# A change to a kernel

A Trainium2 kernel in Tile for eight cores. Each change is traced through the code before it is run; then its result is given, and at the end why.

## The inputs

From the reference program:

~~~python
kernel_name = 'mk_flamingo_gated_d1_seqx_r4_d4fdd2'
~~~

The reference program's inputs, by name, type and shape, before any split over the cores:

~~~text
x: bfloat16 [1, 2048, 256]
ctx_1024: bfloat16 [1, 1601, 256]
g_xattn: bfloat16 [1]
g_ffn: bfloat16 [1]
L0_ffn_gate_w: bfloat16 [256, 8]
L0_ffn_gate_b: bfloat16 [8]
L0_ffn_expert_w: bfloat16 [8, 256, 512]
L0_ffn_expert_b: bfloat16 [8, 512]
L0_ffn_out_w: bfloat16 [512, 256]
L0_ffn_out_b: bfloat16 [256]
~~~

## The kernel

This version passes the check below.

~~~python
import contextlib
from concourse import bass, mybir
from concourse.libnrt import PhysicalAddress
from concourse.replica_groups import get_dma_mask_from_physical, logical_to_physical_core_id
F32 = mybir.dt.float32
F16 = mybir.dt.float16
BF16 = mybir.dt.bfloat16
U32 = mybir.dt.uint32
ACTF = mybir.ActivationFunctionType
ALU = mybir.AluOpType
AX = mybir.AxisListType
ENG = mybir.EngineType
J = 13
LAST = 1601 - 12 * 128
CH = [(0, 5), (5, 9), (9, 13)]
PAIRS = [(0,), (1, 2), (3, 4), (5, 6), (7, 8), (9, 10), (11, 12)]
EPS = 1e-5
FIRST = [4, 1]
def input_shard_spec():
    ax = ("core_a", "core_b", "hbm")
    return {
        "x": (None, ax, None),
        "L0_ffn_expert_w": (ax, None, None),
    }
def kernel(tc, ins, outs):
    nc = tc.nc
    x, ctx = ins["x"], ins["ctx_1024"]
    out = outs[0]
    es = contextlib.ExitStack()
    with es:
        sb = es.enter_context(tc.sbuf_pool(name="sb", bufs=1))
        ps = es.enter_context(tc.psum_pool(name="ps", bufs=1))
        V, G, A_, P, SP = nc.vector, nc.gpsimd, nc.scalar, nc.tensor, nc.sync
        def S(shape, dt, name):
            return sb.tile(shape, dt, name=name)
        def PT(shape, dt):
            return ps.tile(shape, dt, name="pt", tag="t", bufs=2)
        def PS():
            return ps.tile([128, 2, 256], F32, name="pc", tag="s", bufs=3)
        def PW():
            return ps.tile([128, 2, 256], F32, name="pw", tag="w", bufs=1)
        xs = S([128, 2, 272], BF16, "xs")
        E = S([128, J, 272], BF16, "E")
        ew = S([128, 2, 512], BF16, "ew")
        ow = S([128, 4, 256], BF16, "ow")
        gw = S([128, 2, 8], BF16, "gw")
        gbb = S([128, 8], BF16, "gbb")
        eb = S([8, 512], BF16, "eb")
        ob = S([8, 256], BF16, "ob")
        gx = S([128, 1], BF16, "gx")
        gf = S([128, 1], BF16, "gf")
        ET = S([128, J, 2, 128], BF16, "ET")
        Wall = [S([128, 8, 256], BF16, "Wall%d" % c) for c in range(2)]
        Wme = [S([128, 256], BF16, "Wme%d" % c) for c in range(2)]
        stat = [S([128, 2, b - a], F32, "stat%d" % k) for k, (a, b) in enumerate(CH[:2])]
        stats = [S([128, 8, 2, b - a], F32, "stats%d" % k) for k, (a, b) in enumerate(CH[:2])]
        nl = CH[2][1] - CH[2][0]
        m2 = S([128, nl], F32, "m2")
        m2s = S([128, 8, nl], F32, "m2s")
        s2 = S([128, nl], F32, "s2")
        s2s = S([128, 8, nl], F32, "s2s")
        mine = [(stat[0][:, 0, :], stat[0][:, 1, :]), (stat[1][:, 0, :], stat[1][:, 1, :]), (m2[:], s2[:])]
        alls = [(stats[0][:, :, 0, :], stats[0][:, :, 1, :]), (stats[1][:, :, 0, :], stats[1][:, :, 1, :]), (m2s[:], s2s[:])]
        yme = S([128, 2, 256], BF16, "yme")
        yall = [S([128, 8, 256], BF16, "yall%d" % i) for i in range(2)]
        es.enter_context(tc.manual_schedule(engines={ENG.PE, ENG.Activation, ENG.DVE, ENG.Pool}))
        V.memset(E[64:128, 12, 0:256], 0.0)
        SP.dma_start(out=xs[:, :, 0:256], in_=x[0, :, :].rearrange("(p i) d -> p i d", i=2))
        for a, b in ((0, 4), (4, 8), (8, 12)):
            SP.dma_start(out=E[:, a:b, 0:256], in_=ctx[0, a * 128:b * 128, :].rearrange("(j p) d -> p j d", p=128))
        SP.dma_start(out=gf[:], in_=ins["g_ffn"][:].unsqueeze(0).to_broadcast([128, 1]))
        SP.dma_start(out=gx[:], in_=ins["g_xattn"][:].unsqueeze(0).to_broadcast([128, 1]))
        SP.dma_start(out=E[0:LAST, 12, 0:256], in_=ctx[0, 1536:1601, :])
        SP.dma_start(out=gw[:], in_=ins["L0_ffn_gate_w"][:, :].rearrange("(c p) e -> p c e", p=128))
        SP.dma_start(out=ew[:], in_=ins["L0_ffn_expert_w"][0, :, :].rearrange("(c p) h -> p c h", p=128))
        SP.dma_start(out=ow[:], in_=ins["L0_ffn_out_w"][:, :].rearrange("(c p) o -> p c o", p=128))
        SP.dma_start(out=eb[:], in_=ins["L0_ffn_expert_b"][:, :])
        SP.dma_start(out=ob[:], in_=ins["L0_ffn_out_b"][:].unsqueeze(0).to_broadcast([8, 256]))
        SP.dma_start(out=gbb[:], in_=ins["L0_ffn_gate_b"][:].unsqueeze(0).to_broadcast([128, 8]))
        with tc.collective(replica_groups=[list(range(8))],
                           shared_outs=[Wall[0][:], Wall[1][:], stats[0][:], stats[1][:], m2s[:], s2s[:], yall[0][:], yall[1][:]], sems=7) as cc:
            semW, semS0, semS1, semM2, semS2, semY0, semY1 = cc.sems
            px = [ps.tile([128, 512], F32, name="px0", tag="c0", bufs=1)]
            wz = S([128, 512], BF16, "wz")
            V.memset(wz[:], 0.0)
            def warm2(n):
                for _ in range(n):
                    P.matmul(scratch[:].rearrange("p a b -> p (a b)"), wz[:, 0:128], wz[:], start=True, stop=True)
            def warm(n, i=0):
                for _ in range(n):
                    P.matmul(px[i][:], wz[:, 0:128], wz[:], start=True, stop=True)
            mhalf = S([128, 2], F32, "mhalf")
            V.memset(mhalf[:], -0.5)
            tl = S([128, 1], F32, "tl")
            A_.activation(tl[:], mhalf[:, 0:1], ACTF.Exp)
            idb = S([128, 128], BF16, "idb")
            idh = S([128, 128], F16, "idh")
            G.memset(idb[:], 1.0)
            G.affine_select(out=idb[:], in_=idb[:], compare_op=ALU.is_equal, fill=0.0, base=0,
                            pattern=[[-1, 128]], channel_multiplier=1)
            M = S([128, 2, 256], BF16, "M")
            V.memset(M[:], -1.0 / 256.0)
            V.tensor_copy(idh[:], idb[:])
            for c in range(2):
                V.tensor_scalar(M[:, c, c * 128:(c + 1) * 128], idb[:], -1.0 / 256.0, None, ALU.add)
            warm(6)
            st1 = S([128, 2, 6], F32, "st1")
            mv1 = S([128, 2, 2], F32, "mv1")
            ve1 = S([128, 2], F32, "ve1")
            rs1 = S([128, 2], F32, "rs1")
            sd1 = S([128, 2], F32, "sd1")
            xn = S([128, 2, 256], F16, "xn")
            xnT = S([128, 2, 256], F16, "xnT")
            for i in range(2):
                V.bn_stats(st1[:, i, :], xs[:, i, 0:256])
            for i in range(2):
                V.bn_aggr(mv1[:, i, :], st1[:, i, :])
                V.tensor_scalar(ve1[:, i:i + 1], mv1[:, i, 1:2], EPS, None, ALU.add)
                G.tensor_tensor(rs1[:, i:i + 1], ve1[:, i:i + 1], mhalf[:, 0:1], ALU.pow)
            G.tensor_tensor(sd1[:], ve1[:], rs1[:], ALU.mult)
            iop = S([128, 1], F32, "iop")
            G.iota(iop[:], [[1, 1]], base=0, channel_multiplier=1, allow_small_or_imprecise_dtypes=True)
            iok = S([128, 1024], F16, "iok")
            G.iota(iok[:], [[1, 1024]], base=0, channel_multiplier=0, allow_small_or_imprecise_dtypes=True)
            Bp = S([128, 256], F16, "Bp")
            G.memset(Bp[:], 0.0)
            ioe = S([128, 128], F32, "ioe")
            G.iota(ioe[:], [[1, 128]], base=0, channel_multiplier=128, allow_small_or_imprecise_dtypes=True)
            def et(b, eng, tag="t"):
                js = PAIRS[b]
                pt = ps.tile([128, 2, 2, 128], BF16, name={"t": "pt", "s": "pc", "w": "pw"}[tag], tag=tag, bufs={"t": 2, "s": 3, "w": 1}[tag])
                for q, j in enumerate(js):
                    for c in range(2):
                        P.transpose(pt[:, q, c, :], E[:, j, c * 128:(c + 1) * 128], idb[:])
                n = len(js)
                (V.tensor_copy if eng == "v" else A_.copy)(ET[:, js[0]:js[0] + n, :, :], pt[:, 0:n])
            A = S([128, J, 256], F16, "A")
            maxes = {}
            def score(b, between=None):
                js = PAIRS[b]
                n = len(js)
                pc = PS()
                for q, j in enumerate(js):
                    for c in range(2):
                        P.matmul(pc[:, q, :], ET[:, j, c, :], xnT[:, c, :], start=(c == 0), stop=(c == 1))
                j = js[0]
                k = [k for k, (ja, jb) in enumerate(CH) if ja <= j < jb][0]
                o = j - CH[k][0]
                m, ss = mine[k]
                V.tensor_reduce(m[:, o:o + n], pc[:, 0:n, :], AX.X, ALU.max, negate=True)
                for q, j in enumerate(js):
                    A_.activation(A[:, j, :], pc[:, q, :], ACTF.Exp, bias=m[:, o + q:o + q + 1], accum_out=ss[:, o + q:o + q + 1])
                    if between is not None and q == 0:
                        between()
            def share(dst, src, sem, pat):
                inc = cc.remote_dma_broadcast_einops(dst, src, remote_sem=sem, repeat=pat)
                cc.wait_inc(sem, inc, acquire=[dst])
            tgx = S([128, 1], F32, "tgx")
            tgf = S([128, 1], F32, "tgf")
            ptx = [PT([128, 2, 128], F16), ps.tile([128, 2, 128], F16, name="px1", tag="c1", bufs=1)]
            def x_n(i):
                V.tensor_scalar(xn[:, i, :], xs[:, i, 0:256], mv1[:, i, 0:1], rs1[:, i:i + 1], ALU.subtract, ALU.mult)
            def x_T(i):
                for c in range(2):
                    P.transpose(ptx[i][:, c, :], xn[:, i, c * 128:(c + 1) * 128], idh[:])
                V.tensor_copy(xnT[:, :, i * 128:(i + 1) * 128], ptx[i][:])
            et(0, "a", "s")
            et(1, "a", "s")
            x_n(0)
            x_n(1)
            et(2, "a", "s")
            x_T(0)
            et(3, "a")
            x_T(1)
            px.append(ps.tile([128, 512], F32, name="px1", tag="c1", bufs=1))
            et(5, "v", "w")
            et(4, "a")
            score(0)
            A_.activation(tgf[:], gf[:], ACTF.Tanh)
            A_.activation(tgx[:], gx[:], ACTF.Tanh)
            score(1)
            et(6, "v")
            score(2)
            obg = S([8, 256], F32, "obg")
            G.tensor_scalar(obg[:], ob[:], tgf[0:8, :], None, ALU.mult)
            share(stats[0][:], stat[0][:], semS0, "R p k j -> S p R k j")
            score(3)
            ewT = S([128, 2, 4, 128], F16, "ewT")
            pt2 = [ps.tile([128, 4, 128], F32, name="pt", tag="t", bufs=2) for _ in range(2)]
            def ew_T(c):
                for h in range(4):
                    for k in range(2):
                        P.matmul(pt2[c][:, h, :], ew[:, k, h * 128:(h + 1) * 128], M[:, k, c * 128:(c + 1) * 128], start=(k == 0), stop=(k == 1))
            pgc = PW()
            for c in range(2):
                for k in range(2):
                    P.matmul(pgc[:, 0, c * 8:(c + 1) * 8], M[:, k, c * 128:(c + 1) * 128], gw[:, k, :], start=(k == 0), stop=(k == 1))
            for h in range(4):
                P.matmul(pgc[:, 0, 16 + h * 8:24 + h * 8], eb[:, h * 128:(h + 1) * 128], idb[0:8, 0:8], start=True, stop=True)
            gwc = S([128, 2, 8], F16, "gwc")
            V.tensor_copy(gwc[:].rearrange("p c e -> p (c e)"), pgc[:, 0, 0:16])
            ebT = S([128, 4, 8], BF16, "ebT")
            V.tensor_copy(ebT[:].rearrange("p h e -> p (h e)"), pgc[:, 0, 16:48])
            ew_T(0)
            score(4)
            share(stats[1][:], stat[1][:], semS1, "R p k j -> S p R k j")
            def wprime(c):
                pw = PS()
                for h in range(4):
                    P.matmul(pw[:, 0, :], ewT[:, c, h, :], ow[:, h, :], start=(h == 0), stop=(h == 3))
                return pw
            wincs = []
            def wsend(c, pw):
                A_.activation(Wme[c][:], pw[:, 0, :], ACTF.Copy, scale=tgf[:])
                wincs.append(cc.remote_dma_broadcast_einops(Wall[c][:], Wme[c][:], remote_sem=semW, repeat="R p o -> S p R o"))
                if c == 1:
                    cc.wait_inc(semW, sum(wincs), acquire=[Wall[0][:], Wall[1][:]])
            V.tensor_copy(ewT[:, 0], pt2[0][:])
            pg = PW()
            pgv = pg[:].rearrange("p a b -> p (a b)")[:, 0:15 * 8].rearrange("p (j e) -> p j e", e=8)
            A2 = S([128, J, 256], F16, "A2")
            wide = [jb - ja for ja, jb in CH]
            gm = [S([128, n], F32, "gm%d" % k) for k, n in enumerate(wide)]
            df = [S([128, 9, n], F32, "df%d" % k) for k, n in enumerate(wide)]
            ex = [S([128, 9, n], F32, "ex%d" % k) for k, n in enumerate(wide)]
            pr = [S([128, 8, n], F32, "pr%d" % k) for k, n in enumerate(wide)]
            Z = [S([128, n], F32, "Z%d" % k) for k, n in enumerate(wide)]
            rz = [S([128, n], F32, "rz%d" % k) for k, n in enumerate(wide)]
            sc = [S([128, n], F32, "sc%d" % k) for k, n in enumerate(wide)]
            def gmax(k):
                V.tensor_reduce(gm[k][:], alls[k][0].rearrange("p r j -> p j r"), AX.X, ALU.min)
            def diff(k):
                V.tensor_tensor(df[k][:, 0:8, :], gm[k][:].unsqueeze(1).to_broadcast([128, 8, wide[k]]), alls[k][0], ALU.subtract)
                V.tensor_tensor(df[k][:, 8, :], gm[k][:], mine[k][0], ALU.subtract)
            def expo(k):
                A_.activation(ex[k][:], df[k][:], ACTF.Exp)
            def prod(k):
                V.tensor_tensor(pr[k][:], ex[k][:, 0:8, :], alls[k][1], ALU.mult)
            def zsum(k):
                V.tensor_reduce(Z[k][:], pr[k][:].rearrange("p r j -> p j r"), AX.X, ALU.add)
            def recip(k):
                V.reciprocal(rz[k][:], Z[k][:])
            def scale(k):
                V.scalar_tensor_tensor(sc[k][:], rz[k][:], tgx[:], ex[k][:, 8, :], ALU.mult, ALU.mult)
            def a2(j, eng="v"):
                k = [k for k, (ja, jb) in enumerate(CH) if ja <= j < jb][0]
                f = sc[k][:, j - CH[k][0]:j - CH[k][0] + 1]
                if eng == "g":
                    G.tensor_scalar(A2[:, j, :], A[:, j, :], f, None, ALU.mult)
                elif eng == "a":
                    A_.activation(A2[:, j, :], A[:, j, :], ACTF.Copy, scale=f)
                else:
                    V.tensor_scalar(A2[:, j, :], A[:, j, :], f, None, ALU.mult)
            def att(j, i):
                P.matmul(px[i][:, 0:272], A2[:, j, i * 128:(i + 1) * 128], E[:, j, :], start=False, stop=(j == J - 1))
            def early():
                gmax(0)
                diff(0)
                expo(0)
            score(5, early)
            score(6)
            share(m2s[:], m2[:], semM2, "R p j -> S p R j")
            for j in range(J):
                for c in range(2):
                    P.matmul(pgv[:, j, :], ET[:, j, c, :], gwc[:, c, :], start=(c == 0), stop=(c == 1))
            for i in range(2):
                for c in range(2):
                    P.matmul(pgv[:, J + i, :], xnT[:, c, i * 128:(i + 1) * 128], gwc[:, c, :], start=(c == 0), stop=(c == 1))
            pw0 = wprime(0)
            ew_T(1)
            pb = PS()
            for h in range(4):
                P.matmul(pb[0:8, 0, :], ebT[:, h, :], ow[:, h, :], start=(h == 0), stop=(h == 3))
            xg = S([128, 2, 8], F32, "xg")
            prod(0)
            V.tensor_tensor(xg[:], pgv[:, J:J + 2, :], sd1[:].unsqueeze(2).to_broadcast([128, 2, 8]), ALU.mult)
            zsum(0)
            V.tensor_copy(E[:, :, 256:264], pgv[:, 0:J, :])
            G.tensor_copy(xs[:, :, 256:264], xg[:])
            G.tensor_tensor(xs[:, :, 264:272], xg[:], xs[:, :, 256:264], ALU.subtract)
            recip(0)
            V.tensor_tensor(E[:, :, 264:272], pgv[:, 0:J, :], E[:, :, 256:264], ALU.subtract)
            scale(0)
            for i in range(2):
                P.matmul(px[i][:, 0:272], idb[:], xs[:, i, :], start=True, stop=False)
            share(s2s[:], s2[:], semS2, "R p j -> S p R j")
            A_.copy(ewT[:, 1], pt2[1][:])
            gmax(1)
            a2(0)
            a2(3, "g")
            wsend(0, pw0)
            att(0, 0)
            att(0, 1)
            diff(1)
            expo(1)
            pw1 = wprime(1)
            a2(1)
            a2(2)
            a2(4, "a")
            wsend(1, pw1)
            for j in (1, 2):
                att(j, 0)
                att(j, 1)
            for j in (4, 3):
                att(j, 0)
                att(j, 1)
            prod(1)
            gmax(2)
            zsum(1)
            diff(2)
            expo(2)
            recip(1)
            scale(1)
            prod(2)
            a2(5)
            a2(7, "g")
            a2(8, "a")
            zsum(2)
            a2(6)
            recip(2)
            scale(2)
            for j in (5, 6, 8):
                att(j, 0)
                att(j, 1)
            att(7, 0)
            a2(9)
            a2(11, "a")
            a2(10)
            a2(12)
            V.scalar_tensor_tensor(Bp[0:8, :], pb[0:8, 0, :], tgf[0:8, :], obg[:], ALU.mult, ALU.add)
            nf = 9
            for j in (9, 10, 11, 12):
                att(j, 0)
            def T(shape, dt, name):
                return [S(shape, dt, name + str(i)) for i in range(2)]
            xh, xT = T([128, 256], F16, "xh"), T([128, 2, 128], F16, "xT")
            Ys = T([128, 8, 256], F16, "Ys")
            st, mv = S([128, 2, 6], F32, "st2"), S([128, 2, 2], F32, "mv2")
            ve, rs = S([128, 2], F32, "ve2"), S([128, 2], F32, "rs2")
            lsum, lg, mx = T([128, 8], F32, "lsum"), T([128, 8], F32, "lg"), T([128, 8], F32, "mx")
            ix, key, keyh = S([128, 2, 8], U32, "ix"), S([128, 2], F32, "key"), S([128, 2], F16, "keyh")
            dg, mkT = T([128, 8, 128], F16, "dg"), S([128, 2, 128], F16, "mkT")
            keyb = S([128, 128], F16, "keyb")
            mask = S([128, 8, 128], F16, "mask")
            xm = S([128, 2, 8, 128], F16, "xm")
            def to_h(i):
                if i == 0:
                    A_.copy(xh[i][:], px[i][:, 0:256])
                else:
                    A_.activation(xh[i][:], px[i][:, 0:256], ACTF.Copy, scale=rs[:, i:i + 1])
            def to_T(i):
                pt = PT([128, 2, 128], F16)
                for c in range(2):
                    P.transpose(pt[:, c, :], xh[i][:, c * 128:(c + 1) * 128], idh[:])
                A_.copy(xT[i][:], pt[:])
            def multiply(i, q, tag="s"):
                py = {"s": PS, "w": PW, "t": lambda: ps.tile([128, 2, 256], F32, name="pt", tag="t", bufs=2)}[tag]()
                for c in range(2):
                    P.matmul(py[:], xT[i][:, c, :], Wall[c][:, 2 * q:2 * q + 2, :], start=(c == 0), stop=(c == 1))
                return py
            def expert(i, q, tag="s"):
                py = multiply(i, q, tag)
                A_.copy(Ys[i][:, 2 * q:2 * q + 2, :], py[:])
            def pick(i, e, stop=False):
                P.matmul(px[i][:, 0:256], dg[i][:, e, :], Ys[i][:, e, :], start=False, stop=stop, skip_group_check=True)
            def bias(i, stop=False):
                P.matmul(px[i][:, 0:256], mkT[:, i, :], Bp[:], start=False, stop=stop, skip_group_check=True)
            def masks(a, b):
                V.tensor_tensor(mask[:, a:b, :], iok[:, a * 128:b * 128].rearrange("p (e t) -> p e t", t=128),
                                keyb[:].unsqueeze(1).to_broadcast([128, b - a, 128]), ALU.is_equal)
            def masked_x(a, b):
                V.tensor_tensor(xm[:, :, a:b, :], mask[:, a:b, :].unsqueeze(1).to_broadcast([128, 2, b - a, 128]),
                                xT[1][:].unsqueeze(2).to_broadcast([128, 2, b - a, 128]), ALU.mult)
            def masked_expert(e, stop=False):
                for c in range(2):
                    P.matmul(px[1][:, 0:256], xm[:, c, e, :], Wall[c][:, e, :], start=False, stop=(stop and c == 1), skip_group_check=True)
            def finish(i):
                A_.copy(yme[:, i, :], px[i][:, 0:256])
            to_h(0)
            V.bn_stats(st[:, 0, :], px[0][:, 0:256])
            for j in (7, 9, 10, 11, 12):
                att(j, 1)
            to_T(0)
            V.bn_stats(st[:, 1, :], px[1][:, 0:256])
            for i in range(2):
                V.bn_aggr(mv[:, i, :], st[:, i, :])
            V.tensor_scalar(ve[:], mv[:, :, 1], EPS, None, ALU.add)
            G.tensor_tensor(rs[:], ve[:], mhalf[:], ALU.pow)
            for i in range(2):
                V.tensor_reduce(lsum[i][:], px[i][:, 256:272].rearrange("p (h e) -> p e h", h=2), AX.X, ALU.add)
            expert(0, 0)
            to_h(1)
            expert(0, 1)
            for i in range(2):
                V.scalar_tensor_tensor(lg[i][:], lsum[i][:], rs[:, i:i + 1], gbb[:], ALU.mult, ALU.add)
            for i in range(2):
                V.max(mx[i][:], lg[i][:])
            for i in range(2):
                V.max_index(ix[:, i, :], mx[i][:], lg[i][:])
            V.tensor_scalar(key[:], ix[:, :, 0], 128.0, iop[:], ALU.mult, ALU.add)
            V.tensor_scalar(keyh[:], ix[:, :, 0], 128.0, iop[:], ALU.mult, ALU.add)
            V.tensor_scalar(dg[0][:].rearrange("p e t -> p (e t)"), iok[:], key[:, 0:1], rs[:, 0:1], ALU.is_equal, ALU.mult)
            py = multiply(0, 2)
            to_T(1)
            A_.copy(Ys[0][:, 4:6, :], py[:])
            expert(0, 3, "w")
            pk = ps.tile([128, 2, 128], F32, name="pt", tag="t", bufs=2)
            for i in (1, 0):
                P.matmul(pk[:, i, :], keyh[:, i:i + 1].to_broadcast([128, 128]), idh[:], start=True, stop=True)
            expert(1, 0, "t")
            V.tensor_copy(keyb[:], pk[:, 1, :])
            n = 2 * FIRST[1]
            V.tensor_tensor(mkT[:, 0, :], pk[:, 0, :], ioe[:], ALU.is_equal)
            masks(2, 4)
            V.tensor_scalar(dg[1][:, 0:n, :].rearrange("p e t -> p (e t)"), iok[:, 0:n * 128], key[:, 1:2], None, ALU.is_equal)
            masked_x(2, 4)
            masks(4, 8)
            V.tensor_tensor(mkT[:, 1, :], pk[:, 1, :], ioe[:], ALU.is_equal)
            masked_x(4, 6)
            masked_x(6, 8)
            for e in range(8):
                pick(0, e)
            bias(0, True)
            finish(0)
            for e in range(2, 4):
                masked_expert(e)
            pick(1, 0)
            pick(1, 1)
            bias(1)
            for e in range(4, 8):
                masked_expert(e, e == 7)
            finish(1)
            ov = out[0, :, :].rearrange("(r p i) d -> p r i d", p=128, i=2)
            for arm in tc.SwitchCoreId([ENG.Pool, ENG.SP], n=128):
                rank = arm.logical % 8
                base = arm.logical - rank
                root = logical_to_physical_core_id(base)
                pa0 = PhysicalAddress.from_phys(root)
                if rank != 0:
                    mask = get_dma_mask_from_physical(int(arm) % 128, root)
                    for i, sm in enumerate((semY0, semY1)):
                        cc.remote_dma(yall[i][:, rank], yme[:, i], remote_sem=sm, pid=pa0.pnc, routing_id=pa0.rid, dma_engine_mask=mask)
                else:
                    n = sum(bin(get_dma_mask_from_physical(logical_to_physical_core_id(base + r), root)).count("1")
                            for r in range(1, 8))
                    cc.wait_inc(semY0, n, acquire=[yall[0][:]])
                    cc.wait_inc(semY1, n, acquire=[yall[1][:]])
                    for i in range(2):
                        nc.sync.dma_start(out=ov[:, 0, i], in_=yme[:, i])
                        nc.sync.dma_start(out=ov[:, 1:8, i], in_=yall[i][:, 1:8])
~~~

## The check

Each version is built for the chip and then run in the instruction-level simulator with its race detector on. The run must end, and the outputs must be finite and agree with the reference within bounds. A version can fail by a data race, a semaphore race, a deadlock, NaN or inf, wrong values, a read of memory that it has not written, or a refusal by the build. The simulator fills memory that was never written with NaN and refuses most reads of bytes that still belong to an earlier tile. Tile gives a tile its slot at its first write; tiles of one tag take their slots in the order in which the code first writes them, while other ready work may be reordered; a deadlock over slots is found when the kernel is built.

## Change 1, to the kernel above

~~~diff
--- before.py
+++ after.py
@@ -191,21 +191,18 @@
                 for h in range(4):
                     for k in range(2):
                         P.matmul(pt2[c][:, h, :], ew[:, k, h * 128:(h + 1) * 128], M[:, k, c * 128:(c + 1) * 128], start=(k == 0), stop=(k == 1))
+            ew_T(0)
+            V.tensor_copy(ewT[:, 0], pt2[0][:])
+            score(4)
+            share(stats[1][:], stat[1][:], semS1, "R p k j -> S p R k j")
             pgc = PW()
             for c in range(2):
                 for k in range(2):
                     P.matmul(pgc[:, 0, c * 8:(c + 1) * 8], M[:, k, c * 128:(c + 1) * 128], gw[:, k, :], start=(k == 0), stop=(k == 1))
             for h in range(4):
                 P.matmul(pgc[:, 0, 16 + h * 8:24 + h * 8], eb[:, h * 128:(h + 1) * 128], idb[0:8, 0:8], start=True, stop=True)
-            gwc = S([128, 2, 8], F16, "gwc")
-            V.tensor_copy(gwc[:].rearrange("p c e -> p (c e)"), pgc[:, 0, 0:16])
-            ebT = S([128, 4, 8], BF16, "ebT")
-            V.tensor_copy(ebT[:].rearrange("p h e -> p (h e)"), pgc[:, 0, 16:48])
-            ew_T(0)
-            score(4)
-            share(stats[1][:], stat[1][:], semS1, "R p k j -> S p R k j")
             def wprime(c):
-                pw = PS()
+                pw = PS() if c else ps.tile([128, 2, 256], F32, name="pt", tag="t", bufs=2)
                 for h in range(4):
                     P.matmul(pw[:, 0, :], ewT[:, c, h, :], ow[:, h, :], start=(h == 0), stop=(h == 3))
                 return pw
@@ -215,9 +212,6 @@
                 wincs.append(cc.remote_dma_broadcast_einops(Wall[c][:], Wme[c][:], remote_sem=semW, repeat="R p o -> S p R o"))
                 if c == 1:
                     cc.wait_inc(semW, sum(wincs), acquire=[Wall[0][:], Wall[1][:]])
-            V.tensor_copy(ewT[:, 0], pt2[0][:])
-            pg = PW()
-            pgv = pg[:].rearrange("p a b -> p (a b)")[:, 0:15 * 8].rearrange("p (j e) -> p j e", e=8)
             A2 = S([128, J, 256], F16, "A2")
             wide = [jb - ja for ja, jb in CH]
             gm = [S([128, n], F32, "gm%d" % k) for k, n in enumerate(wide)]
@@ -253,12 +247,21 @@
                     V.tensor_scalar(A2[:, j, :], A[:, j, :], f, None, ALU.mult)
             def att(j, i):
                 P.matmul(px[i][:, 0:272], A2[:, j, i * 128:(i + 1) * 128], E[:, j, :], start=False, stop=(j == J - 1))
-            def early():
-                gmax(0)
-                diff(0)
+            def early0():
                 expo(0)
-            score(5, early)
-            score(6)
+            def early1():
+                expo(1)
+            score(5, early0)
+            ew_T(1)
+            gwc = S([128, 2, 8], F16, "gwc")
+            V.tensor_copy(gwc[:].rearrange("p c e -> p (c e)"), pgc[:, 0, 0:16])
+            ebT = S([128, 4, 8], BF16, "ebT")
+            V.tensor_copy(ebT[:].rearrange("p h e -> p (h e)"), pgc[:, 0, 16:48])
+            pg = PW()
+            pgv = pg[:].rearrange("p a b -> p (a b)")[:, 0:15 * 8].rearrange("p (j e) -> p j e", e=8)
+            gmax(0)
+            diff(0)
+            score(6, early1)
             share(m2s[:], m2[:], semM2, "R p j -> S p R j")
             for j in range(J):
                 for c in range(2):
@@ -267,70 +270,61 @@
                 for c in range(2):
                     P.matmul(pgv[:, J + i, :], xnT[:, c, i * 128:(i + 1) * 128], gwc[:, c, :], start=(c == 0), stop=(c == 1))
             pw0 = wprime(0)
-            ew_T(1)
             pb = PS()
             for h in range(4):
                 P.matmul(pb[0:8, 0, :], ebT[:, h, :], ow[:, h, :], start=(h == 0), stop=(h == 3))
+            prod(0)
             xg = S([128, 2, 8], F32, "xg")
-            prod(0)
             V.tensor_tensor(xg[:], pgv[:, J:J + 2, :], sd1[:].unsqueeze(2).to_broadcast([128, 2, 8]), ALU.mult)
             zsum(0)
+            gmax(1)
             V.tensor_copy(E[:, :, 256:264], pgv[:, 0:J, :])
             G.tensor_copy(xs[:, :, 256:264], xg[:])
             G.tensor_tensor(xs[:, :, 264:272], xg[:], xs[:, :, 256:264], ALU.subtract)
             recip(0)
+            diff(1)
+            scale(0)
             V.tensor_tensor(E[:, :, 264:272], pgv[:, 0:J, :], E[:, :, 256:264], ALU.subtract)
-            scale(0)
             for i in range(2):
                 P.matmul(px[i][:, 0:272], idb[:], xs[:, i, :], start=True, stop=False)
             share(s2s[:], s2[:], semS2, "R p j -> S p R j")
-            A_.copy(ewT[:, 1], pt2[1][:])
-            gmax(1)
             a2(0)
             a2(3, "g")
             wsend(0, pw0)
-            att(0, 0)
-            att(0, 1)
-            diff(1)
-            expo(1)
+            A_.copy(ewT[:, 1], pt2[1][:])
+            prod(1)
+            a2(1)
+            zsum(1)
+            gmax(2)
+            a2(2)
+            recip(1)
+            diff(2)
+            scale(1)
+            expo(2)
+            for j in (0, 1, 3):
+                att(j, 0)
+                att(j, 1)
             pw1 = wprime(1)
-            a2(1)
-            a2(2)
             a2(4, "a")
             wsend(1, pw1)
-            for j in (1, 2):
+            a2(5)
+            a2(7, "g")
+            prod(2)
+            a2(6)
+            zsum(2)
+            a2(8)
+            recip(2)
+            scale(2)
+            for j in (2, 4):
                 att(j, 0)
                 att(j, 1)
-            for j in (4, 3):
-                att(j, 0)
-                att(j, 1)
-            prod(1)
-            gmax(2)
-            zsum(1)
-            diff(2)
-            expo(2)
-            recip(1)
-            scale(1)
-            prod(2)
-            a2(5)
-            a2(7, "g")
-            a2(8, "a")
-            zsum(2)
-            a2(6)
-            recip(2)
-            scale(2)
-            for j in (5, 6, 8):
-                att(j, 0)
-                att(j, 1)
-            att(7, 0)
             a2(9)
             a2(11, "a")
             a2(10)
             a2(12)
             V.scalar_tensor_tensor(Bp[0:8, :], pb[0:8, 0, :], tgf[0:8, :], obg[:], ALU.mult, ALU.add)
-            nf = 9
-            for j in (9, 10, 11, 12):
-                att(j, 0)
+            for j, i in ((5, 0), (6, 0), (8, 0), (7, 0), (5, 1), (9, 0), (11, 0), (10, 0), (12, 0), (6, 1), (8, 1), (7, 1), (9, 1)):
+                att(j, i)
             def T(shape, dt, name):
                 return [S(shape, dt, name + str(i)) for i in range(2)]
             xh, xT = T([128, 256], F16, "xh"), T([128, 2, 128], F16, "xT")
@@ -344,10 +338,7 @@
             mask = S([128, 8, 128], F16, "mask")
             xm = S([128, 2, 8, 128], F16, "xm")
             def to_h(i):
-                if i == 0:
-                    A_.copy(xh[i][:], px[i][:, 0:256])
-                else:
-                    A_.activation(xh[i][:], px[i][:, 0:256], ACTF.Copy, scale=rs[:, i:i + 1])
+                A_.copy(xh[i][:], px[i][:, 0:256])
             def to_T(i):
                 pt = PT([128, 2, 128], F16)
                 for c in range(2):
@@ -361,10 +352,10 @@
             def expert(i, q, tag="s"):
                 py = multiply(i, q, tag)
                 A_.copy(Ys[i][:, 2 * q:2 * q + 2, :], py[:])
-            def pick(i, e, stop=False):
-                P.matmul(px[i][:, 0:256], dg[i][:, e, :], Ys[i][:, e, :], start=False, stop=stop, skip_group_check=True)
-            def bias(i, stop=False):
-                P.matmul(px[i][:, 0:256], mkT[:, i, :], Bp[:], start=False, stop=stop, skip_group_check=True)
+            def pick(i, e, dst, start=False):
+                P.matmul(dst, dg[i][:, e, :], Ys[i][:, e, :], start=start, stop=False, skip_group_check=True)
+            def bias(i):
+                P.matmul(px[i][:, 0:256], mkT[:, i, :], Bp[:], start=False, stop=True, skip_group_check=True)
             def masks(a, b):
                 V.tensor_tensor(mask[:, a:b, :], iok[:, a * 128:b * 128].rearrange("p (e t) -> p e t", t=128),
                                 keyb[:].unsqueeze(1).to_broadcast([128, b - a, 128]), ALU.is_equal)
@@ -373,63 +364,79 @@
                                 xT[1][:].unsqueeze(2).to_broadcast([128, 2, b - a, 128]), ALU.mult)
             def masked_expert(e, stop=False):
                 for c in range(2):
-                    P.matmul(px[1][:, 0:256], xm[:, c, e, :], Wall[c][:, e, :], start=False, stop=(stop and c == 1), skip_group_check=True)
-            def finish(i):
-                A_.copy(yme[:, i, :], px[i][:, 0:256])
+                    P.matmul(py1[:, 0, :], xm[:, c, e, :], Wall[c][:, e, :], start=False, stop=(stop and c == 1), skip_group_check=True)
+            def gate_logits(i):
+                V.scalar_tensor_tensor(lg[i][:], lsum[i][:], rs[:, i:i + 1], gbb[:], ALU.mult, ALU.add)
+            def gate_key(i, dst):
+                V.tensor_scalar(dst[:, i:i + 1], ix[:, i, 0:1], 128.0, iop[:], ALU.mult, ALU.add)
+            def stats2(i):
+                V.bn_stats(st[:, i, :], px[i][:, 0:256])
+            def aggr(i):
+                V.bn_aggr(mv[:, i, :], st[:, i, :])
+            def rstd(i):
+                V.tensor_scalar(ve[:, i:i + 1], mv[:, i, 1:2], EPS, None, ALU.add)
+                G.tensor_tensor(rs[:, i:i + 1], ve[:, i:i + 1], mhalf[:, 0:1], ALU.pow)
+            def logit_sum(i):
+                V.tensor_reduce(lsum[i][:], px[i][:, 256:272].rearrange("p (h e) -> p e h", h=2), AX.X, ALU.add)
             to_h(0)
-            V.bn_stats(st[:, 0, :], px[0][:, 0:256])
-            for j in (7, 9, 10, 11, 12):
+            stats2(0)
+            logit_sum(0)
+            aggr(0)
+            rstd(0)
+            to_T(0)
+            for j in (10, 11, 12):
                 att(j, 1)
-            to_T(0)
-            V.bn_stats(st[:, 1, :], px[1][:, 0:256])
-            for i in range(2):
-                V.bn_aggr(mv[:, i, :], st[:, i, :])
-            V.tensor_scalar(ve[:], mv[:, :, 1], EPS, None, ALU.add)
-            G.tensor_tensor(rs[:], ve[:], mhalf[:], ALU.pow)
-            for i in range(2):
-                V.tensor_reduce(lsum[i][:], px[i][:, 256:272].rearrange("p (h e) -> p e h", h=2), AX.X, ALU.add)
+            stats2(1)
+            logit_sum(1)
+            aggr(1)
+            rstd(1)
+            to_h(1)
             expert(0, 0)
-            to_h(1)
-            expert(0, 1)
-            for i in range(2):
-                V.scalar_tensor_tensor(lg[i][:], lsum[i][:], rs[:, i:i + 1], gbb[:], ALU.mult, ALU.add)
-            for i in range(2):
-                V.max(mx[i][:], lg[i][:])
-            for i in range(2):
-                V.max_index(ix[:, i, :], mx[i][:], lg[i][:])
-            V.tensor_scalar(key[:], ix[:, :, 0], 128.0, iop[:], ALU.mult, ALU.add)
-            V.tensor_scalar(keyh[:], ix[:, :, 0], 128.0, iop[:], ALU.mult, ALU.add)
+            py = multiply(0, 1)
+            to_T(1)
+            A_.copy(Ys[0][:, 2:4, :], py[:])
+            expert(0, 2)
+            expert(0, 3, "w")
+            expert(1, 0, "t")
+            gate_logits(0)
+            V.max(mx[0][:], lg[0][:])
+            V.max_index(ix[:, 0, :], mx[0][:], lg[0][:])
+            gate_key(0, key)
+            gate_logits(1)
+            gate_key(0, keyh)
+            V.max(mx[1][:], lg[1][:])
+            V.max_index(ix[:, 1, :], mx[1][:], lg[1][:])
+            gate_key(1, keyh)
+            gate_key(1, key)
             V.tensor_scalar(dg[0][:].rearrange("p e t -> p (e t)"), iok[:], key[:, 0:1], rs[:, 0:1], ALU.is_equal, ALU.mult)
-            py = multiply(0, 2)
-            to_T(1)
-            A_.copy(Ys[0][:, 4:6, :], py[:])
-            expert(0, 3, "w")
             pk = ps.tile([128, 2, 128], F32, name="pt", tag="t", bufs=2)
             for i in (1, 0):
                 P.matmul(pk[:, i, :], keyh[:, i:i + 1].to_broadcast([128, 128]), idh[:], start=True, stop=True)
-            expert(1, 0, "t")
             V.tensor_copy(keyb[:], pk[:, 1, :])
             n = 2 * FIRST[1]
-            V.tensor_tensor(mkT[:, 0, :], pk[:, 0, :], ioe[:], ALU.is_equal)
             masks(2, 4)
             V.tensor_scalar(dg[1][:, 0:n, :].rearrange("p e t -> p (e t)"), iok[:, 0:n * 128], key[:, 1:2], None, ALU.is_equal)
             masked_x(2, 4)
+            V.tensor_tensor(mkT[:, 0, :], pk[:, 0, :], ioe[:], ALU.is_equal)
             masks(4, 8)
             V.tensor_tensor(mkT[:, 1, :], pk[:, 1, :], ioe[:], ALU.is_equal)
             masked_x(4, 6)
             masked_x(6, 8)
             for e in range(8):
-                pick(0, e)
-            bias(0, True)
-            finish(0)
+                pick(0, e, px[0][:, 0:256])
+            py1 = PS()
+            for e in range(2):
+                pick(1, e, py1[:, 0, :], e == 0)
+            bias(0)
+            A_.copy(yme[:, 0, :], px[0][:, 0:256])
             for e in range(2, 4):
                 masked_expert(e)
-            pick(1, 0)
-            pick(1, 1)
             bias(1)
+            y1 = S([128, 256], F32, "y1")
+            A_.copy(y1[:], px[1][:, 0:256])
             for e in range(4, 8):
                 masked_expert(e, e == 7)
-            finish(1)
+            V.scalar_tensor_tensor(yme[:, 1, :], py1[:, 0, :], rs[:, 1:2], y1[:], ALU.mult, ALU.add)
             ov = out[0, :, :].rearrange("(r p i) d -> p r i d", p=128, i=2)
             for arm in tc.SwitchCoreId([ENG.Pool, ENG.SP], n=128):
                 rank = arm.logical % 8
~~~

### Trace

1. Hunks in order.
 - `V.tensor_copy(ewT[:, 0], pt2[0][:])` moves ahead of score(4). The pgc matmuls (tag "w") move behind the stats[1] share.
 - `wprime(0)` takes tag "t" instead of "s".
 - `early` (gmax(0), diff(0), expo(0)) becomes early0 = expo(0) and early1 = expo(1). ew_T(1), the gwc/ebT copies, pg, gmax(0) and diff(0) now sit between score(5) and score(6).
 - The middle phase is re-sequenced (prod, gmax, diff, scale, a2, att). a2(8) moves to DVE.
 - `to_h(1)` loses its rs scale. pick takes a destination, and bias always stops.
 - The tail is split per i. py1 (tag "s") collects block 1, y1 is new, and yme[:, 1] is formed with rs on DVE.

2. Tag "t", bufs 2. First writes in code order: ptx[0], et(3), et(4), et(6), pt2[0], pt2[1], pw0, then to_T(0), to_T(1), expert(1,0,"t"), pk.
 - pt2[0] takes a slot that an earlier et copy has freed. It is freed by `V.tensor_copy(ewT[:, 0], pt2[0][:])`, which now comes before score(4).
 - pt2[1] takes et(6)'s slot. pw0 then takes pt2[0]'s slot and is freed by wsend(0) on ScalarE.
 - Does pw0 depend on the later copy of pt2[1]? No: it needs only the slot that the ewT[:, 0] copy freed. No cycle arises here.

3. Tags "w" and "s".
 - pgc follows et(5), whose DVE copy comes earlier. pgc is freed by the gwc and ebT copies, which stand before score(6)'s reduce on DVE. pg is first written after score(6). The PE's pg matmuls therefore wait on DVE work that waits only on earlier PE work.
 - On "s", the scores are followed by pb, pw1, expert(0,0), multiply(0,1), expert(0,2) and py1. pb is freed by the Bp instruction, and the others by ScalarE copies placed before py1's predecessors need them. The three slots suffice.

4. The callbacks of the score function. The lines are `if between is not None and q == 0: between()`, with PAIRS[5] = (9, 10) and PAIRS[6] = (11, 12). score(5, early0) runs as follows.
 - The matmuls and the DVE reduce are issued.
 - At q=0 the Exp of A[:, 9] is issued, then early0() issues `A_.activation(ex[0][:], df[0][:], ACTF.Exp)`.
 - At q=1 the Exp of A[:, 10] is issued.
 Who has written df[0] by then? Its only writer is `diff(k)`, through the two lines `V.tensor_tensor(df[k][:, 0:8, :], ...)` and `V.tensor_tensor(df[k][:, 8, :], ...)`. The old early() called gmax(0) and diff(0) right before expo(0). In the new text `gmax(0)` and `diff(0)` are called once, after `score(5, early0)`, behind ew_T(1) and the gwc copies.

5. Could the call order be misread because early0 is a closure? The def only binds the name. The body runs inside score(5), while the instructions are being traced. df[0] is a tile of its own name in the bufs=1 pool, shape [128, 9, 5], with no memset and no earlier write. expo(0) is therefore traced with no producer for df[0], and diff(0), traced later, becomes a write after that read. Dependencies follow traced order, so no semaphore can make expo(0) wait for diff(0). expo(0) is also not called again later in the text.

6. The second callback. score(6, early1) issues the Exp of A[:, 11], then expo(1), which reads df[1], shape [128, 9, 4]. Its writer diff(1) is now after recip(0), following gmax(1) after zsum(0). This is the same inversion: df[1] has no writer before its reader. For k=2, diff(2) precedes expo(2) with scale(1) between them, so that one is in order.

7. What the early reads feed. ex[0] goes to prod(0) and scale(0), then to sc[0] and A2, and ex[1] likewise. If the read were let through, unwritten SBUF is NaN in the simulator, so NaN would follow in Z and sc. The read of unwritten bytes comes first. df[0] also has no slot until its first write in diff(0), so the reader has no assigned bytes at that point. How the builder words this is not among the printed lines.

8. Order of the att accumulations.
 - i=0 runs 0, 1, 3, 2, 4, 5, 6, 8, 7, 9, 11, 10, 12.
 - i=1 runs 0, 1, 3, 2, 4, 5, 6, 8, 7, 9, then 10, 11, 12.
 Each lists all 13, with j=12 last carrying stop. The start matmul on idb and xs precedes them. A2[:, 3] comes from `a2(3, "g")`, issued before the att loop, and each other a2 also precedes its att.

9. The block 1 algebra. xT[1] is now unscaled, dg[1] is 0/1, and `yme[:, 1]` = py1·rs + y1, with y1 = px[1] plus the bias. Is rs counted twice? to_h(1) no longer applies it, so it is applied once.
 - py1 starts with e == 0. Under the Trainium skill's accumulation rule, `first_mm` clears its bank's bits and the later matmuls add.
 - py1 owns a bank separate from px[1].
 - The final DVE instruction has one PSUM tensor input, py1, while y1 is in SBUF, so it keeps to the limit the Trainium skill gives for VectorE.

10. Tail coverage. Ys[0] is filled 0:2, 2:4, 4:6 and 6:8, and Ys[1] 0:2. mask and xm cover 2:8. rs[:, 0:1] precedes gate_logits(0), and key and keyh are written before dg and pk read them. yme[:, 0] and yme[:, 1] are both written before the remote sends. Nothing further is found.

11. Weighing. The slot, accumulation and scaling changes hold. The certain fault, on every schedule, is expo(0) in score(5) reading df[0] before any instruction has written it, repeated with df[1] in score(6). NaN in the outputs would be the consequence, and a stop in the builder over the unslotted tile is a possible other face of the same fault. The forecast is that the version fails as a read of memory never written.

Verdict before the run: it reads memory that it has not written, or goes out of bounds (chance of passing: 3 in 100).

### Result

The version read memory that it had not written, or went out of bounds.

~~~text
concourse.bass_interp.WorkerFailure: Worker process crashed during simulation: 1 (exit code 1), 2 (exit code 1), 3 (exit code 1), 4 (exit code 1), 5 (exit code 1), 6 (exit code 1), 7 (exit code 1), 8 (exit code 1)
Worker 1 raised RuntimeError: Attempt to read data for sbuf tensor df0_315 (id: 58) accessed memory that's uninitialized
(The other workers' errors are in this exception's `raised`, and on stderr.)
~~~

## Trying a fix

Steps 4 to 6 found it: worker 1's `df0_315` is `df[0]`, read uninitialized by `expo(0)` inside `score(5, early0)`; `df[1]` hides behind it. Each `expo` must follow its `diff`. Moving the two readers keeps the changed DVE order.

~~~diff
--- before.py
+++ after.py
@@ -250,7 +250,5 @@
             def early0():
                 expo(0)
-            def early1():
-                expo(1)
-            score(5, early0)
+            score(5)
             ew_T(1)
             gwc = S([128, 2, 8], F16, "gwc")
@@ -262,5 +260,5 @@
             gmax(0)
             diff(0)
-            score(6, early1)
+            score(6, early0)
             share(m2s[:], m2[:], semM2, "R p j -> S p R j")
             for j in range(J):
@@ -284,4 +282,5 @@
             recip(0)
             diff(1)
+            expo(1)
             scale(0)
             V.tensor_tensor(E[:, :, 264:272], pgv[:, 0:J, :], E[:, :, 256:264], ALU.subtract)
~~~

`expo(0)` now follows `diff(0)`, and `expo(1)` stands between `diff(1)` and `prod(1)`, so both tiles have writers first. ScalarE now waits on `diff(1)` before `wsend(0)`. That wait needs only statistics sent earlier and PE work already queued, so no cycle appears. No tile or slot is added. The remaining risk is a second fault in the reordered tail that the first one hid, but its tags, groups and scaling trace cleanly. Chance of passing: 88 in 100.

The patched version passed the check.

The pass confirms that every `expo` now reads a written `df`. The patch cures the fault but moves both readers: `expo(0)` leaves `score(5)`, where the passing kernel also had it, and `expo(1)` leaves `score(6)`, its new place in change 1. Putting `gmax(0)` and `diff(0)` back into `early0` would also have put the writer of `df[0]` before its reader. The forecast's "only statistics sent earlier and PE work already queued" is false: on DVE, `diff(1)` also stands behind `prod(0)`, which needs ScalarE's `expo(0)`. Neither move was tested alone; the version was not run on a chip.

## Why change 1 failed

By the code and the message, a read like `expo(0)`'s, of a tile that only its own core writes, needs a write that is traced before it; such a writer traced later can only be ordered after the read. In the passing kernel, `early()` kept `gmax(0)`, `diff(0)`, `expo(0)` in that order.

A chip would be harmed too (not run): `expo(0)` would take whatever bytes lay there and feed `prod(0)` and `scale(0)`, hence `A2`.

The trace in hindsight. The forecast was right, by the real cause. Steps 4 and 5 decided it.

Step 7 is false where it says "the reader has no assigned bytes at that point": the build produced a program, and the simulator tried to read an allocated tensor. This also settles the doubt in step 11 about a stop in the builder: there was none.

The second inversion, in step 6, shows in no printed message: `expo(0)` comes before `expo(1)` on ScalarE, and its read is the one reported. The patched version has neither.

To carry over. When calls are moved, place each in traced order; for a call inside a callback such as `early`, that is the point where the function that runs the callback calls it. Then check that all the bytes each call reads have been written by calls earlier in that order (here `diff(k)` for `df[k]`).
